# A change to a kernel

A Trainium2 kernel in Tile. Each change is traced through the code before it is run; then its result is given, and at the end why.

## The inputs

From the reference program:

~~~python
kernel_name = 'mk_gnn_resnorm_d4_gnn_r8_44db38'
~~~

The reference program's inputs, by name, type and shape:

~~~text
x: float32 [6250, 128]
src: int32 [100000]
dst: int32 [100000]
edge_attr_128: float32 [100000, 128]
edge_type_3: int32 [100000]
edge_weight: float32 [100000]
L0_gnn_u: float32 [64, 128]
L0_gnn_W0: float32 [128, 384]
L0_gnn_b0: float32 [128]
L0_gnn_W1: float32 [128, 128]
L0_gnn_b1: float32 [128]
L0_gnn_W2: float32 [128, 128]
L0_gnn_b2: float32 [128]
L0_gnn_g0: float32 [128]
L0_gnn_bt0: float32 [128]
L0_gnn_g1: float32 [128]
L0_gnn_bt1: float32 [128]
L0_gnn_g2: float32 [128]
L0_gnn_bt2: float32 [128]
L1_gnn_W: float32 [128, 128]
L1_gnn_b: float32 [128]
L2_gnn_Wmsg: float32 [3, 256, 128]
L2_gnn_bmsg: float32 [3, 128]
L2_gnn_Wupd: float32 [256, 128]
L2_gnn_bupd: float32 [128]
L2_gnn_gamma: float32 [128]
L2_gnn_beta: float32 [128]
L3_gnn_W: float32 [128, 128]
L3_gnn_b: float32 [128]
L3_gnn_gamma: float32 [128]
L3_gnn_beta: float32 [128]
~~~

## The kernel

This version passes the check below. Parts that the changes do not touch are left out, as marked.

~~~python
import math
from contextlib import ExitStack
import concourse.bass as bass
import concourse.tile as tile
from concourse import mybir
from concourse._compat import with_exitstack
from concourse.masks import make_identity
F32 = mybir.dt.float32
F16 = mybir.dt.float16
BF16 = mybir.dt.bfloat16
I32 = mybir.dt.int32
AF = mybir.ActivationFunctionType
OP = mybir.AluOpType
AX = mybir.AxisListType
N, E, D = 6250, 100000, 128
NW = 49
NP = NW * 128
NB = 13
# ... lines 19 to 22 left out
NBD, CB, NCH = 23, 34, 782
# ... lines 24 to 41 left out
def window(c0, c1, sg=6.0, pad=3):
    lo = int(math.floor(quant(128.0 * c0 / E, -sg))) - pad
    hi = int(math.ceil(quant(128.0 * c1 / E, sg))) + pad + 1
    return max(lo, 0), min(hi, NP)
WIN = [window(c, c + 1) for c in range(NCH)]
# ... lines 47 to 82 left out
SPILL = (("six", 1, I32), ("yix", 1, I32), ("dh", 1, F16), ("dl", 1, F32), ("wt", 1, F32), ("sta", 5, F16))
class Gnn:
# ... lines 85 to 88 left out
    def setup(self):
# ... lines 90 to 92 left out
        make_identity(nc, self.ident)
        ws = ExitStack()
        wt = ws.enter_context(tc.tile_pool(name="wtmp", bufs=1))
        def load(name, src, shape, pool=c):
            t = pool.tile(shape, F32, name=name)
            nc.scalar.dma_start(t, src)
            return t
        def col(name, src):
            return load(name, src.rearrange("(d o) -> d o", o=1), [128, 1])
        def row(name, src):
            return load(name, src.rearrange("(o d) -> o d", o=1), [1, 128])
        def brow(name, src):
            return load(name, bass.AP(tensor=src.tensor, offset=src.offset, ap=[[0, 128], [1, 128]]), [128, 128])
        w0 = load("w0", a["L0_gnn_W0"], [128, 384], wt)
        w1 = load("w1", a["L0_gnn_W1"], [128, 128], wt)
        w2 = load("w2", a["L0_gnn_W2"], [128, 128], wt)
        l1w = load("l1w", a["L1_gnn_W"], [128, 128], wt)
        u0 = col("u0", a["L0_gnn_u"][0])
        self.l0b = [col(f"l0b{i}", a[f"L0_gnn_b{i}"]) for i in range(3)]
        self.l0g = [col(f"l0g{i}", a[f"L0_gnn_g{i}"]) for i in range(3)]
        self.l0t = [col(f"l0t{i}", a[f"L0_gnn_bt{i}"]) for i in range(3)]
        self.l1b = brow("l1b", a["L1_gnn_b"])
        wm = load("wm", a["L2_gnn_Wmsg"].rearrange("t (k d) h -> d t k h", k=2), [128, 3, 2, 128], wt)
        bm = load("bm", a["L2_gnn_bmsg"].rearrange("t h -> h t"), [128, 3])
        wu = load("wu", a["L2_gnn_Wupd"].rearrange("(k d) h -> d k h", k=2), [128, 2, 128], wt)
        self.l2gam = brow("l2gam", a["L2_gnn_gamma"])
        self.l2bet = brow("l2bet", a["L2_gnn_beta"])
        self.l3w = load("l3w", a["L3_gnn_W"], [128, 128])
        self.l3b = col("l3b", a["L3_gnn_b"])
        self.l3g = col("l3g", a["L3_gnn_gamma"])
        self.l3t = col("l3t", a["L3_gnn_beta"])
        with tc.tile_pool(name="wps", bufs=2, space=bass.MemoryType.PSUM) as ps:
            def tr(name, src, pool=c):
                p = ps.tile([128, 128], F32, name="wtr")
                nc.tensor.transpose(p, src, self.ident)
                t = pool.tile([128, 128], F32, name=name)
                nc.scalar.copy(t, p)
                return t
            self.w0a = tr("w0a", w0[:, 0:128])
            self.w0b = tr("w0b", w0[:, 128:256])
            w0c = tr("w0c", w0[:, 256:384], wt)
            self.w12 = [tr("w1t", w1), tr("w2t", w2)]
            self.l1wt = tr("l1wt", l1w)
            p = ps.tile([128, 128], F32, name="wtr")
            nc.tensor.matmul(p[:, 0:1], w0c, u0, start=True, stop=True)
            self.b0 = c.tile([128, 1], F32, name="b0")
            nc.vector.tensor_add(self.b0, p[:, 0:1], self.l0b[0])
            self.m2 = c.tile([128, 3, 128], F32, name="m2")
            self.p2 = c.tile([128, 4, 128], F32, name="p2")
            nc.vector.tensor_copy(self.p2[:, 0, :], wu[:, 0, :])
            for t in range(3):
                for k, dst in ((0, self.m2[:, t, :]), (1, self.p2[:, 1 + t, :])):
                    wmt = tr(f"wmt{t}{k}", wm[:, t, k, :], wt)
                    p = ps.tile([128, 128], F32, name="wtr")
                    nc.tensor.matmul(p, wmt, wu[:, 1, :], start=True, stop=True)
                    nc.scalar.copy(dst, p)
            b2 = wt.tile([1, 4, 128], F32, name="b2")
            nc.sync.dma_start(b2[:, 0, :], a["L2_gnn_bupd"].rearrange("(o d) -> o d", o=1))
            for t in range(3):
                p = ps.tile([128, 128], F32, name="wtr")
# ... lines 153 to 166 stand in the diff
        self.st = c.tile([128, NW, NST], F32, name="st")
        self.bns = [c.tile([128, NB, 6], F32, name=f"bns{i}") for i in range(4)]
        self.f3 = c.tile([128, NW, 3], F32, name="f3")
        self.dvd = self.dram.tile([1, NP], F32, name="dvd")
        self.bad = c.tile([128, 64], F32, name="bad")
        self.nbad = 0
        self.nc.vector.memset(self.bad, 0.0)
    def load_x(self, pool):
        nc, a = self.nc, self.a
        self.xn = pool.tile([128, NW, 128], F32, name="xn")
        nc.vector.memset(self.xn[:, NW - 1, :], 0.0)
        nc.scalar.dma_start(self.xn[:, 0:NW - 1, :], a["x"][0:128 * (NW - 1)].rearrange("(w p) d -> p w d", p=128))
        nc.scalar.dma_start(self.xn[0:N - 128 * (NW - 1), NW - 1, :], a["x"][128 * (NW - 1):N])
    def x_block(self, wk, b, bufs=2):
        nc, a = self.nc, self.a
        k = min(4, NW - 4 * b)
        t = wk.tile([128, 4, 128], F32, name="xb", bufs=bufs)
        if b < NB - 1:
            nc.sync.dma_start(t, self.rows_ap(a["x"], b, k))
        else:
            nc.vector.memset(t[:, 0, :], 0.0)
            nc.sync.dma_start(t[0:N - 512 * b, 0, :], a["x"][512 * b:N])
        return t[:, 0:k, :]
    def transpose_block(self, ps, wk, b, bufs=2, x=None):
        nc = self.nc
        k = min(4, NW - 4 * b)
        if x is None:
            x = self.xn[:, 4 * b:4 * b + k, :]
        p = ps.tile([128, 512], F32, name="xtr", bufs=1)
        for j in range(k):
            nc.tensor.transpose(p[:, 128 * j:128 * j + 128], x[:, j, :], self.ident)
        t = wk.tile([128, 512], F32, name="xt", bufs=bufs)
        nc.scalar.copy(t[:, 0:128 * k], p[:, 0:128 * k])
        return t
    def bcast(self, p, col, b):
        for j in range(min(4, NW - 4 * b)):
            self.nc.tensor.transpose(p[:, 128 * j:128 * j + 128],
                                     col[:, 4 * b + j:4 * b + j + 1].to_broadcast([128, 128]), self.ident)
    def ln(self, wk, dst, y, k, act=False):
        nc = self.nc
        s = wk.tile([128, 4, 6], F32, name="lns")
        mv = wk.tile([128, 4, 2], F32, name="lnm")
        for j in range(k):
            nc.vector.bn_stats(s[:, j, :], y[:, j, :])
        for j in range(k):
            nc.vector.bn_aggr(mv[:, j, :], s[:, j, :])
        r = wk.tile([128, 4], F32, name="lnr")
        nc.vector.tensor_scalar(r[:, 0:k], mv[:, 0:k, 1], EPS, None, op0=OP.add)
        nc.scalar.activation(r[:, 0:k], r[:, 0:k], AF.Sqrt)
        nc.vector.reciprocal(r[:, 0:k], r[:, 0:k])
        if act:
            nc.vector.scalar_tensor_tensor(mv[:, 0:k, 0], mv[:, 0:k, 0], -1.0, r[:, 0:k], op0=OP.mult, op1=OP.mult)
        for j in range(k):
            if act:
                nc.scalar.activation(dst[:, j, :], y[:, j, :], AF.Identity, bias=mv[:, j, 0:1], scale=r[:, j:j + 1])
            else:
                nc.vector.tensor_scalar(dst[:, j, :], y[:, j, :], mv[:, j, 0:1], r[:, j:j + 1],
                                        op0=OP.subtract, op1=OP.mult)
    def rows_ap(self, d, b, k):
        return d[512 * b:512 * b + 128 * k].rearrange("(j p) d -> p j d", p=128)
    def stats_block(self, wk, b):
        nc = self.nc
        k = min(4, NW - 4 * b)
        s = slice(4 * b, 4 * b + k)
        st, f3 = self.st[:, s], self.f3[:, s]
        nc.vector.tensor_scalar(st[:, :, 5], st[:, :, 0], 1.0, None, op0=OP.max)
        nc.vector.tensor_copy(st[:, :, 11], st[:, :, 5])
        nc.vector.tensor_scalar(st[:, :, 10], st[:, :, 5], SX, None, op0=OP.mult)
        nc.vector.reciprocal(st[:, :, 5], st[:, :, 5])
        nc.vector.tensor_mul(f3, st[:, :, 1:4], st[:, :, 5:6].to_broadcast([128, k, 3]))
        nc.vector.tensor_scalar(st[:, :, 6], st[:, :, 4], 1.0, None, op0=OP.add)
        m = wk.tile([128, 2, 4], F32, name="dm")
        nc.vector.tensor_scalar(m[:, 0, :k], st[:, :, 6], 0.0, None, op0=OP.is_gt)
        nc.vector.tensor_scalar(m[:, 1, :k], m[:, 0, :k], -1.0, 1.0, op0=OP.mult, op1=OP.add)
        nc.vector.tensor_mul(st[:, :, 6], st[:, :, 6], m[:, 0, :k])
        nc.vector.tensor_add(st[:, :, 6], st[:, :, 6], m[:, 1, :k])
        nc.scalar.activation(st[:, :, 6], st[:, :, 6], AF.Sqrt)
        nc.vector.reciprocal(st[:, :, 6], st[:, :, 6])
        nc.vector.tensor_mul(st[:, :, 6], st[:, :, 6], m[:, 0, :k])
        nc.vector.tensor_scalar(st[:, :, 8], st[:, :, 5], 1.0 / SX, None, op0=OP.mult)
        nc.vector.tensor_scalar(st[:, :, 9], st[:, :, 5], 1.0 / SY, None, op0=OP.mult)
    def node_l1(self, ps, wk, b, acc, cs, cd):
        nc = self.nc
        k = min(4, NW - 4 * b)
        x = self.xn[:, 4 * b:4 * b + k, :]
        for j in range(k):
            xs = wk.tile([128, 128], F32, name="n1x")
            nc.scalar.activation(xs, x[:, j, :], AF.Copy, scale=self.st[:, 4 * b + j, cd:cd + 1])
            nc.tensor.matmul(acc[:, 128 * j:128 * j + 128], xs, self.ident, start=False, stop=(j == k - 1),
                             skip_group_check=True)
        ag = wk.tile([128, 512], F32, name="ag")
        nc.scalar.copy(ag[:, 0:128 * k], acc[:, 0:128 * k])
        q = ps.tile([128, 4, 128], F32, name="n1", bufs=1)
        y = wk.tile([128, 4, 128], F32, name="n1y")
        for j in range(k):
            nc.tensor.matmul(q[:, j, :], ag[:, 128 * j:128 * j + 128], self.l1wt, start=True, stop=True)
        for j in range(k):
            nc.vector.scalar_tensor_tensor(y[:, j, :], q[:, j, :], self.st[:, 4 * b + j, cs:cs + 1], self.l1b,
                                           op0=OP.mult, op1=OP.add)
        nc.vector.scalar_tensor_tensor(y[:, 0:k], y[:, 0:k], 0.0, x, op0=OP.max, op1=OP.add)
        self.ln(wk, x, y, k, act=True)
    def node_l2(self, ps, wk, b, q, sc, xt):
        nc = self.nc
        k = min(4, NW - 4 * b)
        y = wk.tile([128, 4, 128], F32, name="n2y")
        for j in range(k):
            nc.scalar.activation(y[:, j, :], q[:, j, :], AF.Copy, scale=self.st[:, 4 * b + j, sc:sc + 1])
# ... lines 274 to 281 stand in the diff
                                               y[:, j, :], op0=OP.mult, op1=OP.add)
        self.ln(wk, y, y, k, act=True)
        gb = self.l2gam[:, None, :].to_broadcast([128, k, 128])
        bb = self.l2bet[:, None, :].to_broadcast([128, k, 128])
        nc.vector.tensor_mul(y[:, 0:k], y[:, 0:k], gb)
        nc.vector.tensor_add(y[:, 0:k], y[:, 0:k], bb)
        nc.scalar.activation(y[:, 0:k], y[:, 0:k], AF.Gelu)
        xb = self.xn[:, 4 * b:4 * b + k, :]
        nc.vector.scalar_tensor_tensor(y[:, 0:k], xb, 2.0, y[:, 0:k], op0=OP.mult, op1=OP.add)
        self.ln(wk, xb, y, k, act=True)
    def turn(self, ps, wk, b, agg):
        q = ps.tile([128, 4, 128], F32, name="n2q", bufs=1)
        for j in range(min(4, NW - 4 * b)):
            self.nc.tensor.transpose(q[:, j, :], agg[:, 128 * j:128 * j + 128], self.ident)
        return q
    def dinv_row(self, ps, wk):
        nc = self.nc
        p = ps.tile([128, 512], F32, name="xtr", bufs=1)
        nc.tensor.transpose(p[0:NW, 0:128], self.st[:, :, 6], self.ident)
        t = wk.tile([NW, 128], F32, name="dvt", bufs=1)
        nc.scalar.copy(t, p[0:NW, 0:128])
        nc.sync.dma_start(self.dvd.rearrange("o (w p) -> (o w) p", p=128), t)
    def store_x3(self, z, b, k, d):
        nc = self.nc
        for j in range(k):
            nc.scalar.activation(z[:, j, :], self.xn[:, 4 * b + j, :], AF.Copy, scale=self.st[:, 4 * b + j, 6:7])
        nc.sync.dma_start(self.rows_ap(d, b, k), z[:, 0:k])
    def node_l3(self, ps, wk, b, agg, h):
        nc = self.nc
        w = min(512, NP - 512 * b)
        z = wk.tile([128, 512], F32, name="n3z")
        dv = wk.tile([128, 512], F32, name="n3dv")
        nc.sync.dma_start(dv[:, :w], bass.AP(tensor=self.dvd.tensor, offset=self.dvd.offset + 512 * b, ap=[[0, 128], [1, w]]))
        nc.vector.tensor_mul(z[:, :w], agg[:, :w], dv[:, :w])
        p = ps.tile([128, 512], F32, name="n3", bufs=1)
        nc.tensor.matmul(p[:, :w], self.l3w, z[:, :w], start=True, stop=True)
        self.mlp_relu(b, h, p, self.l3b, 3)
    def finish_l3(self, h):
        nc, tc = self.nc, self.tc
        with tc.tile_pool(name="f3p", bufs=2, space=bass.MemoryType.PSUM) as ps, tc.tile_pool(name="f3w", bufs=2) as wk:
            sc = self.bn_scale(wk, self.bns[3], self.l3g, self.l3t)
            def done(wk, b, k):
                if b < NB - 1:
                    nc.sync.dma_start(self.rows_ap(self.out, b, k), self.xn[:, 4 * b:4 * b + k, :])
                else:
                    nc.sync.dma_start(self.out[512 * b:N], self.xn[0:N - 512 * b, 4 * b, :])
            self.bn_out(ps, wk, h, sc, done)
    def token(self, i):
        self.tok.append(i.ins)
    def pace(self, i):
        k = int(self.npace * PACE)
        self.npace += 1
        if k < len(self.tok):
            self.tc.add_manual_dep(i.ins, self.tok[k].name, NOSYNC, reason="pace")
    def check(self, wk, v, bound, op):
        nc = self.nc
        p, f = v.shape
        t = wk.tile([128, 128], F32, name="ck")
        if isinstance(bound, float):
            nc.vector.tensor_scalar(t[:p, :f], v, bound, None, op0=op)
# ... lines 342 to 345 left out
    def front(self, sc):
# ... lines 347 to 357 left out
        nc.vector.tensor_scalar(pf[:, 2:3], pf[:, 2:3], 128.0, None, op0=OP.mult)
# ... lines 359 to 376 left out
        nc.vector.tensor_scalar(self.wsb, pf[0:NW, 0:1], float(LROW), None, op0=OP.mult)
# ... lines 378 to 394 left out
    def front_group(self, g, wk, ps):
# ... lines 396 to 418 left out
        nc.vector.scalar_tensor_tensor(f[:R, 5], f[:R, 2], float(NP), f[:R, 0], op0=OP.mult, op1=OP.add)
# ... lines 420 to 454 left out
        nc.scalar.copy(one["wt"][:, 0:R], pw)
        nc.scalar.activation(sta[:, 0:R, 3], pw, AF.Copy, scale=SWT)
        nc.vector.scalar_tensor_tensor(sta[:, 0:R, 4], pw, SWT, sta[:, 0:R, 3], op0=OP.mult, op1=OP.subtract)
        for n, k, dt in SPILL:
            nc.sync.dma_start(self.spill[n][:, sl, :], o[n][:, 0:R, :])
        if nd > 0:
            Dv = self.VD.rearrange("p c v i -> p v c i")[:, :, r0 // 2:(r0 + nd) // 2, :]
            nc.vector.tensor_scalar(db[:, :nd], db[:, :nd], 0.0, TW - 1.0, op0=OP.max, op1=OP.min)
            nc.vector.scalar_tensor_tensor(Dv[:, 0], pr(ty[:, :nd]), TW, pr(db[:, :nd]), op0=OP.mult, op1=OP.add)
# ... lines 464 to 517 left out
    def sort_back(self, b, w, ps, oh, sl, ix):
# ... lines 519 to 521 left out
        for h0 in range(0, CB // 2, 6):
# ... lines 523 to 528 left out
            for v in range(NV):
                src = self.V[:, :, v] if v < 2 else self.VD[:, :, v - 2]
                self.token(nc.vector.tensor_tensor(pv[:, 0:n, v], oh[:, h0:h1],
                                                   src[:, 17 * b + h0:17 * b + h1, None, :].to_broadcast([128, n, NW, 2]),
                                                   op=OP.mult))
# ... lines 534 to 538 left out
        if b < B1:
# ... lines 540 to 548 left out
            nc.vector.scalar_tensor_tensor(cl[:, 1, 0:NW], gt[:, 2], -TW, cs[:, 2], op0=OP.mult, op1=OP.add)
            if b < B2:
                nc.vector.scalar_tensor_tensor(gt[:, 2], cs[:, 2], 0.0, gt[:, 0], op0=OP.is_gt, op1=OP.subtract)
                nc.vector.tensor_sub(gt[:, 3], gt[:, 0], gt[:, 1])
                nc.vector.scalar_tensor_tensor(self.celle[:, b, 0:NW], gt[:, 3], 65536.0, gt[:, 2], op0=OP.mult, op1=OP.add)
# ... lines 554 to 556 left out
        nc.vector.tensor_scalar(L[:, 0], cs[:, 0], 0.0, float(4352 * 128 * b), op0=OP.is_gt, op1=OP.mult)
        nc.vector.scalar_tensor_tensor(L[:, 1], cs[:, 0], 2048.0, cs[:, 1], op0=OP.mult, op1=OP.add)
        self.token(nc.vector.tensor_add(L[:, 0], L[:, 0], L[:, 1]))
        lp = ce[:, 256:384]
# ... lines 561 to 565 left out
    def load_level(self, r, w, ps, w48=None):
# ... lines 567 to 584 left out
        nc.vector.tensor_scalar(f[:, 0:n], Li[:, 1, 0:n], 0.0, 1000.0, op0=OP.is_equal, op1=OP.mult)
# ... lines 586 to 589 left out
    def l0_group(self, first_group, rs, wss, w, ps, after=None):
        nc, a = self.nc, self.a
        for t0 in range(0, len(wss), 3):
            k = min(3, len(wss) - t0)
            acc = ps.tile([128, 3, 130], F32, name="acc")
            first = True
            for j in range(k):
                ws = wss[t0 + j]
                oh = {}
                for q in range(0, len(rs), 4):
# ... lines 600 to 607 left out
                    for i in range(n):
# ... lines 609 to 613 left out
                        nc.tensor.matmul(acc[:, j, 0:129], o[:, i // 2, :, i % 2], g[:, 0:129], start=first, stop=(r == rs[-1]),
# ... lines 615 to 617 left out
            if first_group:
                nc.scalar.copy(d, acc[:, 0:k, 0:129])
            else:
                nc.vector.tensor_add(d, d, acc[:, 0:k, 0:129])
            if after is not None:
                after(wss[t0] + k)
    def l0(self, xs, srt, h1):
        nc, tc = self.nc, self.tc
        with tc.tile_pool(name="gat", bufs=2) as w, ExitStack() as pst:
# ... lines 627 to 708 left out
    def mlp_rest(self, h, done, xsrc=None):
        nc, tc = self.nc, self.tc
        with tc.tile_pool(name="n0p", bufs=2, space=bass.MemoryType.PSUM) as ps, tc.tile_pool(name="n0w", bufs=2) as wk:
            for l in range(2):
                sc = self.bn_scale(wk, self.bns[l], self.l0g[l], self.l0t[l])
                ws = wk.tile([128, 128], F32, name="n0ws", bufs=1)
                nc.vector.tensor_scalar(ws, self.w12[l], sc[:, 0:1], None, op0=OP.mult)
# ... lines 716 to 726 left out
    def bn_out(self, ps, wk, h, sc, done, xsrc=None):
# ... lines 728 to 740 left out
    def store_hl(self, hl, d, b, k):
# ... lines 742 to 745 left out
        nc.vector.scalar_tensor_tensor(t[:, :, 1, :], x, SX, t[:, :, 0, :], op0=OP.mult, op1=OP.subtract)
        if d is not None:
            nc.sync.dma_start(self.rows_ap(d, b, k), t.rearrange("p j h d -> p j (h d)"))
    def build(self):
# ... lines 750 to 752 left out
        for ks in KGROUPS:
            specs = [("t", X1, F16, self.at), ("e", X2, I32, self.ae), ("w", X3, F32, self.aw)]
            span = spans(ks)
            for w0 in range(0, NW, WB):
# ... lines 757 to 776 left out
                for nm, nb, dt, dst in specs:
                    for b in span:
# ... lines 779 to 781 left out
                        for m in self.masks(nm, b):
                            l = hot[b]
                            if m is not None:
# ... lines 785 to 790 left out
                                else:
                                    self.pace(nc.vector.tensor_tensor(l[:, 0:w2], hot[b][:, 0:w2],
                                                                      pv(m)[:, :, None, :].to_broadcast([128, w2, 128, 2]),
                                                                      op=OP.mult))
# ... lines 795 to 803 left out
                                stage = self.bst.tile([128, 1024], F32, name="bs", bufs=5).bitcast(dt)
                                stage = stage.rearrange("p (j n) -> p j n", n=512)
                            p = ps.tile([128, 512], F32, name="bA")
                            for i, (b, x0, x1, l) in enumerate(todo):
                                o = x0 - span[b][0]
                                nc.tensor.matmul(p[:, x0 - 512 * k:x1 - 512 * k], l[:, j // 2, :, j % 2],
                                                 rhs[b][:, j // 2, o:o + x1 - x0, j % 2], start=(i == 0),
                                                 stop=(i == len(todo) - 1), skip_group_check=True)
                            nc.scalar.activation(stage[:, j % J, 0:nco], p[:, 0:nco], AF.Copy,
                                                 scale=1.0 / SWT if nm == "w" else 1.0)
                            if j % J == J - 1 or j == wn - 1:
                                j0 = j - j % J
                                nc.sync.dma_start(dst[k][:, w0 + j0:w0 + j + 1, :], stage[:, 0:j + 1 - j0, 0:nco])
    def masks(self, nm, b):
        if nm == "t":
            return [None]
        if nm == "e":
            return [self.celle[:, b]]
        return [(self.cellf[:, b] if b < BA else self.cellw[:, b - BA])[:, i] for i in range(2)]
    def stats(self, ps, wk, b, parts):
        nc = self.nc
        sta = ps.tile([128, 512], F32, name="lsta", bufs=1)
        nc.tensor.matmul(sta, self.zero16[:, 0:128], self.zero16, start=True, stop=False, skip_group_check=True)
        cs = [c for c in range(NCH) if touch(c, b)]
        for i in range(0, len(cs), 2):
            for c, o in zip(cs[i:i + 2], self.hot2(wk, cs[i:i + 2], "o2h")):
                lo, hi = WIN[c]
                x0, x1 = max(lo, 512 * b), min(hi, 512 * b + 512)
                if x0 < x1:
                    nc.tensor.matmul(sta[0:5, x0 - 512 * b:x1 - 512 * b], self.sta[:, c, :], o[:, x0 - lo:x1 - lo],
                                     start=False, stop=False, skip_group_check=True)
            if i * parts // len(cs) != (i + 2) * parts // len(cs):
                yield
        self.take_stats(ps, wk, b, sta)
    def hot2(self, wk, cs, name="o2"):
        nc = self.nc
        w = max(WIN[c][1] - WIN[c][0] for c in cs)
        o = wk.tile([128, 176, 2], F16, name=name, bufs=4)
        n = len(cs)
        nc.vector.tensor_tensor(o[:, 0:w, 0:n], self.iop[:, 0:w, 0:n],
                                self.dh[:, None, cs[0]:cs[0] + n].to_broadcast([128, w, n]), op=OP.is_equal)
        return [o[:, :, i] for i in range(n)]
    def layer(self, l):
        nc, tc = self.nc, self.tc
        ix = self.yix if l == 2 else self.six
        table = {1: self.t1d, 2: self.t2d, 3: self.t3d}[l]
        X = {1: X1, 2: X2, 3: X3}[l]
        c0 = min(c for c in range(NCH) if WIN[c][1] > X)
        kd = blocks(X)
        WG = 7
        with tc.tile_pool(name="lw", bufs=2, reuse_waits="tile") as wk, \
                tc.tile_pool(name="lp", bufs=1, space=bass.MemoryType.PSUM, reuse_waits="tile") as ps:
            if l == 3:
                h = self.hl2.rearrange("p a b c -> p (a b c)").bitcast(F32)
                zero = wk.tile([128, 512], F32, name="z32", bufs=1)
                nc.vector.memset(zero, 0.0)
            else:
                zero = self.zero16
            tails = {b: [c for c in range(c0, NCH) if touch(c, b)] if 512 * b + 512 > X else [] for b in range(NB)}
            acc, dfin, known, cur = {}, set(), set(), [()]
# ... lines 864 to 870 stand in the diff
                return acc[b]
            def finish(b, q=None):
                k = min(4, NW - 4 * b)
                if l == 3:
                    for j in range(k):
                        nc.tensor.matmul(acc[b][:, 128 * j:128 * j + 128], self.z3[:, 4 * b + j, :], self.ident,
                                         start=False, stop=False, skip_group_check=True)
                    self.node_l3(ps, wk, b, acc[b], h)
                    return
                if l == 1:
                    self.node_l1(ps, wk, b, acc[b], 8, 10)
                    self.store_hl(self.hl2, None, b, k)
                    self.y_block(ps, wk, b)
                else:
                    if q is None:
                        ag = wk.tile([128, 512], F32, name="ag")
                        nc.scalar.copy(ag[:, 0:128 * k], acc[b][:, 0:128 * k])
                        q = self.turn(ps, wk, b, ag)
                    xt = wk.tile([128, 512], F32, name="xt", bufs=2)
                    nc.sync.dma_start(xt[:, 0:128 * k], self.x2t[:, 512 * b:512 * b + 128 * k])
                    self.node_l2(ps, wk, b, q, 9, xt)
                    self.store_x3(self.z3[:, 4 * b:4 * b + k], b, k, self.t3d)
            def dense(b):
                n = cols(X, b)
                q = None
                if l == 2:
                    S = [ps.tile([128, 512], F32, name=f"lS{v}", bufs=1) for v in range(3)]
                else:
                    A = bank(b)
                st = cur[0] = self.stats(ps, wk, b, NW // WG) if l == 1 else iter(())
                for w0 in range(0, NW, WG):
                    next(st, None)
                    if l == 2:
                        t = wk.tile([128, WG, 512], F16, name="dat")
                        nc.sync.dma_start(t[:, :, 0:n], self.at[b][:, w0:w0 + WG, 0:n])
                        e = wk.tile([128, WG, 512], I32, name="dae")
                        nc.sync.dma_start(e[:, :, 0:n], self.ae[b][:, w0:w0 + WG, :])
                        eh = e.rearrange("p w n -> p (w n)").bitcast(F16).rearrange("p (w n h) -> p w n h", w=WG, h=2)
                    elif l == 1:
                        t = wk.tile([128, WG, 512], F16, name="dat", bufs=3)
                        nc.sync.dma_start(t[:, :, 0:n], self.at[b][:, w0:w0 + WG, :])
                    else:
                        t = wk.tile([128, WG, 512], F32, name="daw", bufs=3)
                        nc.sync.dma_start(t[:, :, 0:n], self.aw[b][:, w0:w0 + WG, :])
                    for j in range(WG):
                        ws = w0 + j
                        if l == 3:
                            nc.tensor.matmul(A[:, 0:n], self.z3[:, ws, :], t[:, j, 0:n],
                                             start=(ws == 0 and not tails[b]), stop=False, skip_group_check=True)
                        elif l == 1:
                            for p in range(2):
                                nc.tensor.matmul(A[:, 0:n], self.hl1[:, ws, p, :], t[:, j, 0:n],
                                                 start=(ws == 0 and p == 0 and not tails[b]), stop=False, skip_group_check=True)
                        else:
                            for p in range(2):
                                for v in range(3):
                                    m = t[:, j, 0:n] if v == 0 else eh[:, j, 0:n, v - 1]
                                    nc.tensor.matmul(S[v][:, 0:n], self.hl2[:, ws, p, :], m, start=(ws == 0 and p == 0),
                                                     stop=(ws == NW - 1 and p == 1))
                    yield
                if l == 2:
                    sv = []
                    for v in range(3):
                        sv.append(wk.tile([128, 512], F32, name="sv", bufs=3))
                        nc.scalar.activation(sv[v][:, 0:n], S[v][:, 0:n], AF.Copy, scale=SY / SX * (1.0 if v == 0 else 2.0 ** 24))
                    if tails[b]:
                        for v in range(3):
                            nc.tensor.matmul(bank(b)[:, 0:n], self.ms[:, v, :], sv[v][:, 0:n], start=False, stop=False,
                                             skip_group_check=True)
                    else:
                        q = ps.tile([128, 4, 128], F32, name="n2q", bufs=1)
                        for j in range(n // 128):
                            for v in range(3):
                                nc.tensor.matmul(q[:, j, :], sv[v][:, 128 * j:128 * j + 128], self.ms[:, v, :],
                                                 start=(v == 0), stop=(v == 2))
                for _ in st:
                    pass
                dfin.add(b)
# ... lines 949 to 955 stand in the diff
            nt = NCH - c0
            fin = [b for b in range(NB) if tails[b]]
            for i, c in enumerate(range(c0, NCH)):
                lo, hi = WIN[c]
                if l < 3:
                    g = wk.tile([128, 256], F16, name="tg", bufs=12)
                else:
                    g = wk.tile([128, 128], F32, name="tg3", bufs=12)
                nc.gpsimd.indirect_dma_start(out=g, out_offset=None, in_=table,
                                             in_offset=bass.IndirectOffsetOnAxis(ap=ix[:, c:c + 1], axis=0))
                if l < 3:
                    if i % 2 == 0:
                        pair = self.hot2(wk, list(range(c, min(NCH, c + 2))))
                    o = pair[i % 2]
                    parts = [g[:, 0:128], g[:, 128:256]]
                else:
                    o = wk.tile([128, 256], F32, name="to3", bufs=4)
                    nc.vector.tensor_scalar(o[:, 0:hi - lo], self.iof[:, 0:hi - lo], self.dl[:, c:c + 1],
                                            self.wt[:, c:c + 1], op0=OP.is_equal, op1=OP.mult)
                    parts = [g]
                for b in range(max(lo, X // 512 * 512) // 512, (hi - 1) // 512 + 1):
                    x0, x1 = max(lo, 512 * b, X), min(hi, 512 * b + 512)
                    for part in parts:
                        if x0 < x1:
                            nc.tensor.matmul(bank(b)[:, x0 - 512 * b:x1 - 512 * b], part, o[:, x0 - lo:x1 - lo],
                                             start=False, stop=False, skip_group_check=True)
                while done * nt < (i + 1) * steps and next(gen, None) is None and done < steps:
                    done += 1
                for b in list(fin):
                    if l == 1 and b >= kd and b not in known and touch(c, b):
                        known.add(b)
                        for _ in cur[0]:
                            pass
                        for _ in self.stats(ps, wk, b, 1):
                            pass
                    if tails[b][-1] <= c and (b >= kd or b in dfin):
                        fin.remove(b)
                        finish(b)
            for _ in gen:
                pass
            for b in fin:
                finish(b)
            if l == 1:
                self.dinv_row(ps, wk)
        if l == 3:
            self.finish_l3(h)
    def take_stats(self, ps, wk, b, sta):
        nc = self.nc
        k = min(4, NW - 4 * b)
        t = wk.tile([8, 512], F32, name="tst")
        nc.scalar.copy(t[0:5], sta[0:5])
        p = ps.tile([128, 4, 8], F32, name="xtr", bufs=1)
        for j in range(k):
            nc.tensor.transpose(p[:, j, 0:5], t[0:5, 128 * j:128 * j + 128], self.ident[0:5, 0:5])
        s = self.st[:, 4 * b:4 * b + k]
        nc.vector.tensor_copy(s[:, :, 1:4], p[:, 0:k, 0:3])
        nc.vector.tensor_add(s[:, :, 0], s[:, :, 1], s[:, :, 2])
        nc.vector.tensor_add(s[:, :, 0], s[:, :, 0], s[:, :, 3])
        t2 = wk.tile([128, 4, 2], F32, name="tst2")
        nc.vector.tensor_copy(t2[:, 0:k], p[:, 0:k, 3:5])
        nc.vector.tensor_add(s[:, :, 4], t2[:, 0:k, 0], t2[:, 0:k, 1])
        nc.vector.tensor_scalar(s[:, :, 4], s[:, :, 4], 1.0 / SWT, None, op0=OP.mult)
        self.stats_block(wk, b)
    def y_block(self, ps, wk, b):
        nc = self.nc
        k = min(4, NW - 4 * b)
        xt = self.transpose_block(ps, wk, b)
        nc.sync.dma_start(self.x2t[:, 512 * b:512 * b + 128 * k], xt[:, 0:128 * k])
        for j in range(k):
# ... lines 1025 to 1029 left out
            nc.vector.scalar_tensor_tensor(t[:, :, 1, :], p, SY, t[:, :, 0, :], op0=OP.mult, op1=OP.subtract)
            nc.sync.dma_start(self.t2d.rearrange("(t n) d -> n t d", t=3)[n0:n0 + 128],
                              t.rearrange("p t h d -> p t (h d)"))
    def fast(self):
# ... lines 1034 to 1040 left out
        self.aw = [dr.tile([128, NW, cols(X3, k)], F32, name=f"aw{k}") for k in range(blocks(X3))]
        with tc.tile_pool(name="fc", bufs=1) as self.fc:
            flat = self.fc.tile([128, NW * 129], F32, name="flat")
            self.S = flat.rearrange("p (w d) -> p w d", d=129)
            self.flat = flat[:, 0:NP]
            self.xn = self.flat.rearrange("p (w d) -> p w d", d=128)
            self.ms = self.fc.tile([128, 3, 128], F32, name="ms")
            nc.vector.tensor_copy(self.ms[:, 0], self.m2[:, 2])
            for t in range(2):
                nc.vector.tensor_sub(self.ms[:, 1 + t], self.m2[:, t], self.m2[:, 2])
            srt = ExitStack()
            self.front(srt.enter_context(tc.tile_pool(name="sc", bufs=1, side="right")))
            h1 = ExitStack()
            xs = ExitStack()
            with tc.tile_pool(name="l0s", bufs=1) as sp, tc.tile_pool(name="bst", bufs=2) as self.bst, \
                    tc.tile_pool(name="bw", bufs=1) as bw, \
                    tc.tile_pool(name="bp", bufs=2, space=bass.MemoryType.PSUM) as self.bp:
                self.bw = [bw]
                self.eix = sp.tile([128, NW, NLEV], I32, name="eix")
                self.cell = sp.tile([128, B1, 2, NW + 1], F16, name="cell")
                self.cellw = sp.tile([128, B3 - BA, 2, NW + 1], F16, name="cellw")
                self.cellf = sp.tile([128, BA, 2, NW + 1], F32, name="cellf")
                nc.vector.memset(self.cellw[:, :, :, NW:NW + 1], 0.0)
                nc.vector.memset(self.cellf[:, :, :, NW:NW + 1], 0.0)
                self.celle = sp.tile([128, B2, NW + 1], BF16, name="celle")
                nc.vector.memset(self.cell[:, :, :, NW:NW + 1], 0.0)
                nc.vector.memset(self.celle[:, :, NW:NW + 1], 0.0)
                self.G = sp.tile([128, NG, 132], F32, name="G")
                self.slv = sp.tile([128, NW, NLEV + 1], F16, name="slv")
                nc.vector.memset(self.slv, 0.0)
                self.ng = 0
                nc.vector.memset(self.G[:, :, 128:129], 1.0)
                self.l0(xs, srt, h1)
                self.build()
                xs.close()
                self.open_l1(h1)
                self.mlp_rest(self.flat, lambda wk, b, k: self.store_hl(self.hl1, self.t1d, b, k), self.x_block)
            with h1, tc.tile_pool(name="hp", bufs=1) as self.hp:
                self.hl2 = self.hp.tile([128, NW, 2, 128], F16, name="hl2")
                for l in (1, 2, 3):
                    if self.stop == l:
                        break
                    self.layer(l)
                if self.stop:
                    for b in range(NB):
                        if b < NB - 1:
                            nc.sync.dma_start(self.rows_ap(self.out, b, 4), self.xn[:, 4 * b:4 * b + 4, :])
                        else:
                            nc.sync.dma_start(self.out[512 * b:N], self.xn[0:N - 512 * b, 4 * b, :])
    def guard(self):
        nc, tc = self.nc, self.tc
        with tc.tile_pool(name="gdp", bufs=1, space=bass.MemoryType.PSUM) as ps, tc.tile_pool(name="gdw", bufs=1) as wk:
            sq = wk.tile([128, 3, 128], F32, name="gdq")
            nc.scalar.activation(sq, self.m2, AF.Square)
            p = ps.tile([1, 512], F32, name="gdp")
            one = wk.tile([128, 1], F32, name="gd1")
            nc.vector.memset(one, 1.0)
            nc.tensor.matmul(p[:, 0:384], one, sq, start=True, stop=True)
            s = wk.tile([1, 512], F32, name="gds")
            nc.vector.tensor_copy(s[:, 0:384], p[:, 0:384])
# ... lines 1101 to 1107 stand in the diff
            r = wk.tile([128, 1], F32, name="gdr")
            nc.vector.tensor_reduce(r, self.bad, axis=AX.X, op=OP.max)
            p = ps.tile([1, 512], F32, name="gdp")
            nc.tensor.matmul(p[:, 0:1], r, one, start=True, stop=True)
            fi = wk.tile([1, 1], I32, name="gdi")
            nc.vector.tensor_copy(fi, p[:, 0:1])
            rv = nc.values_load(fi[0:1, 0:1], min_val=0, max_val=128)
        return rv
    def gen_agg(self, dst, M, seg, lhs, nper=1):
        nc, tc = self.nc, self.tc
        HB = 7
        with tc.tile_pool(name="gc", bufs=1) as gc, tc.tile_pool(name="gk", bufs=2) as gk, \
                tc.tile_pool(name="gp", bufs=1, space=bass.MemoryType.PSUM) as gp:
            zero = gc.tile([128, 512], F32, name="gz")
            nc.vector.memset(zero, 0.0)
            io = gc.tile([128, 512 * HB], F32, name="gio")
            for half in range(2):
                n0 = 512 * HB * half
                nb = min(HB, NB - HB * half)
                W = 512 * nb
                nc.gpsimd.iota(io, pattern=[[1, 512 * HB]], base=n0, channel_multiplier=0,
                               allow_small_or_imprecise_dtypes=True)
                acc = gp.tile([128, HB, 512], F32, name="gacc")
                for b in range(nb):
                    nc.tensor.matmul(acc[:, b, :], zero[:, 0:128], zero, start=True, stop=False, skip_group_check=True)
                def body(e0, rows, per):
                    sg = gk.tile([128, UN], I32, name="gsg")
                    nc.sync.dma_start(sg[:rows, :per], seg[bass.ds(e0, rows * per)].rearrange("(p u) -> p u", u=per))
                    sf = gk.tile([128, UN], F32, name="gsf")
                    nc.vector.tensor_copy(sf[:rows, :per], sg[:rows, :per])
                    get = lhs(gk, e0, rows, per)
                    for u in range(per):
                        l = get(u)
                        oh = gk.tile([128, 512 * HB], F32, name="goh")
                        nc.vector.tensor_scalar(oh[:rows, :W], io[:rows, :W], sf[:rows, u:u + 1], None, op0=OP.is_equal)
                        for b in range(nb):
                            nc.tensor.matmul(acc[:M, b, :], l, oh[:rows, 512 * b:512 * b + 512],
                                             start=False, stop=False, skip_group_check=True)
                with tc.For_i(0, CH * 128, 128 * UN) as e0:
                    body(e0, 128, UN)
                body(CH * 128, ET, 1)
                for b in range(nb):
                    w = min(512, NP - n0 - 512 * b)
                    nc.scalar.copy(dst[:M, n0 + 512 * b:n0 + 512 * b + w], acc[:M, b, :w])
    def lhs_rows(self, src):
        nc = self.nc
        def f(gk, e0, rows, per):
            t = gk.tile([128, UN, 128], F32, name="grow")
            nc.sync.dma_start(t[:rows, :per, :], src[bass.ds(e0, rows * per)].rearrange("(p u) d -> p u d", u=per))
            return lambda u: t[:rows, u, :]
        return f
    def lhs_ones(self):
        nc = self.nc
        def f(gk, e0, rows, per):
            t = gk.tile([128, 8], F32, name="gone")
            nc.vector.memset(t, 1.0)
            return lambda u: t[:rows, 0:1]
        return f
    def ld(self, gk, name, src, e0, rows, per, dt):
        t = gk.tile([128, UN], dt, name=name)
# ... lines 1168 to 1183 left out
    def lhs_gather(self, table, typed=False, weighted=False):
        nc, a = self.nc, self.a
        def f(gk, e0, rows, per):
            ix = self.ld(gk, "gix", a["src"], e0, rows, per, I32)
            if typed:
# ... lines 1189 to 1193 left out
                nc.vector.scalar_tensor_tensor(ix[:rows, :per], tf[:rows, 0, :per], float(NP), tf[:rows, 1, :per],
                                               op0=OP.mult, op1=OP.add)
# ... lines 1196 to 1198 left out
            def get(u):
                nc.gpsimd.indirect_dma_start(out=t[:rows, u, :], out_offset=None, in_=table,
                                             in_offset=bass.IndirectOffsetOnAxis(ap=ix[:rows, u:u + 1], axis=0))
                if weighted:
                    nc.vector.tensor_scalar(t[:rows, u, :], t[:rows, u, :], w[:rows, u:u + 1], None, op0=OP.mult)
# ... lines 1204 to 1206 left out
    def general(self):
# ... lines 1208 to 1211 left out
        with tc.tile_pool(name="gagg", bufs=1) as ga:
# ... lines 1213 to 1218 left out
            with tc.tile_pool(name="gsw", bufs=2) as wk:
                for b in range(NB):
                    self.stats_block(wk, b)
                with tc.tile_pool(name="gdr", bufs=1, space=bass.MemoryType.PSUM) as ps:
# ... lines 1223 to 1228 left out
            with tc.tile_pool(name="gnh", bufs=1) as hp:
                h = hp.tile([128, NP], F32, name="h0")
                with tc.tile_pool(name="gnp", bufs=2, space=bass.MemoryType.PSUM) as ps, tc.tile_pool(name="gnw", bufs=2) as wk:
# ... lines 1232 to 1239 left out
            with tc.tile_pool(name="gnp", bufs=2, space=bass.MemoryType.PSUM) as ps, tc.tile_pool(name="gnw", bufs=2) as wk:
                for b in range(NB):
                    acc = ps.tile([128, 512], F32, name="gac")
                    nc.tensor.matmul(acc[:, 0:blk(b).shape[1]], self.ident, blk(b), start=True, stop=False, skip_group_check=True)
                    self.node_l1(ps, wk, b, acc, 5, 11)
# ... lines 1245 to 1254 left out
            with tc.tile_pool(name="gnp", bufs=2, space=bass.MemoryType.PSUM) as ps, tc.tile_pool(name="gnw", bufs=2) as wk:
# ... lines 1256 to 1260 left out
            with tc.tile_pool(name="gnh", bufs=1) as hp:
                h = hp.tile([128, NP], F32, name="h3")
                with tc.tile_pool(name="gnp", bufs=2, space=bass.MemoryType.PSUM) as ps, tc.tile_pool(name="gnw", bufs=2) as wk:
# ... lines 1264 to 1275 left out
    def rows_to_cols(self, agg, m, c0):
        nc = self.nc
        with self.tc.tile_pool(name="rtc", bufs=2, space=bass.MemoryType.PSUM) as ps:
# ... lines 1279 to 1329 left out
~~~

## The check

Each version is built for the chip and then run in the instruction-level simulator with its race detector on. The run must end, and the outputs must be finite and agree with the reference within bounds. A version can fail by a data race, a semaphore race, a deadlock, NaN or inf, wrong values, a read of memory that it has not written, or a refusal by the build. The simulator fills memory that was never written with NaN and refuses most reads of bytes that still belong to an earlier tile. Tile gives a tile its slot at its first write; tiles of one tag take their slots in the order in which the code first writes them, while other ready work may be reordered; a deadlock over slots is found when the kernel is built.

## Change 1, to the kernel above

~~~diff
--- before.py
+++ after.py
@@ -153,14 +153,15 @@
                 nc.tensor.matmul(p[0:1, :], bm[:, t:t + 1], wu[:, 1, :], start=True, stop=True)
                 nc.scalar.copy(b2[:, 1 + t, :], p[0:1, :])
             b2 = b2.rearrange("o t d -> o (t d)")
-            self.b2 = c.tile([1, 2, 512], F16, name="b2h")
-            nc.vector.tensor_copy(self.b2[:, 0], b2)
+            self.b2 = c.tile([2, 640], F16, name="b2h")
+            row = wt.tile([1, 640], F16, name="b2r")
             lo = wt.tile([1, 512], F32, name="b2l")
-            nc.vector.tensor_sub(lo, b2, self.b2[:, 0])
-            nc.vector.tensor_scalar(self.b2[:, 1], lo, 2048.0, None, op0=OP.mult)
-            self.one2 = c.tile([1, 2, 128], F16, name="one2")
-            nc.vector.memset(self.one2[:, 0], 1.0)
-            nc.vector.memset(self.one2[:, 1], 1.0 / 2048.0)
+            nc.vector.memset(row[:, 512:640], 1.0 / 2048.0)
+            nc.vector.memset(self.b2[0:1, 512:640], 1.0)
+            nc.vector.tensor_copy(self.b2[0:1, 0:512], b2)
+            nc.vector.tensor_sub(lo, b2, self.b2[0:1, 0:512])
+            nc.vector.tensor_scalar(row[:, 0:512], lo, 2048.0, None, op0=OP.mult)
+            nc.sync.dma_start(self.b2[1:2], row)
         ws.close()
     def alloc_state(self):
         c = self.const
@@ -274,8 +275,7 @@
         for j in range(k):
             p = ps.tile([128, 4, 128], F32, name="n2a")
             nc.tensor.matmul(p, xt[:, 128 * j:128 * j + 128], self.p2, start=True, stop=False)
-            for h in range(2):
-                nc.tensor.matmul(p, self.one2[:, h], self.b2[:, h], start=False, stop=(h == 1))
+            nc.tensor.matmul(p, self.b2[:, 512:640], self.b2[:, 0:512], start=False, stop=True)
             nc.vector.tensor_add(y[:, j, :], y[:, j, :], p[:, 0, :])
             for t in range(3):
                 nc.vector.scalar_tensor_tensor(y[:, j, :], p[:, 1 + t, :], self.f3[:, 4 * b + j, t:t + 1],
@@ -864,7 +864,7 @@
             def bank(b):
                 if b not in acc:
                     if tails[b]:
-                        acc[b] = ps.tile([128, 512], F32, name="lacc", bufs=2)
+                        acc[b] = ps.tile([128, 512], F32, name="lacc", bufs=2 if l == 1 else 3)
                         nc.tensor.matmul(acc[b], zero[:, 0:128], zero, start=True, stop=False, skip_group_check=True)
                     else:
                         acc[b] = ps.tile([128, 512], F32, name="ld", bufs=2)
@@ -949,7 +949,7 @@
                 if not tails[b]:
                     finish(b, q)
                 yield
-            dorder = sorted(range(kd), key=lambda b: 0 if l == 1 and b == 0 else 1 if tails[b] else 2)
+            dorder = sorted(range(kd), key=lambda b: 0 if b == 0 else 1 if tails[b] else 2)
             steps = (NW // WG + 1) * kd
             gen = (x for b in dorder for x in dense(b))
             done = 0
@@ -1101,7 +1101,7 @@
             v = wk.tile([1, 384], F32, name="gdv")
             nc.vector.tensor_scalar(v, s[:, 0:384], 300.0, None, op0=OP.is_gt)
             nc.vector.tensor_reduce(self.bad[0:1, 63:64], v, axis=AX.X, op=OP.max)
-            nc.scalar.activation(s, self.b2[:, 0], AF.Square)
+            nc.scalar.activation(s, self.b2[0:1, 0:512], AF.Square)
             v = wk.tile([1, 512], F32, name="gdb")
             nc.vector.tensor_scalar(v, s, 1e6, None, op0=OP.is_gt)
             nc.vector.tensor_reduce(self.bad[0:1, 62:63], v, axis=AX.X, op=OP.max)
~~~

### Trace

1. The diff, in order:
   - Setup: `self.b2` goes from [1, 2, 512] to [2, 640] F16 in the constant pool. `self.one2` disappears. A new `row` [1, 640] F16 is taken from `wt`, and a sync DMA fills partition 1.
   - `node_l2`: two K=1 matmuls into `n2a` become one K=2 matmul.
   - `bank`: `lacc` takes 3 PSUM slots when l is 2 or 3, and 2 when l is 1.
   - `dorder`: block 0 goes first for every layer.
   - `guard`: the Square input is `self.b2[0:1, 0:512]`.

2. Who writes each byte of `self.b2`?
   - Partition 0, columns 512:640, is set by `memset(self.b2[0:1, 512:640], 1.0)`. Columns 0:512 come from `tensor_copy(self.b2[0:1, 0:512], b2)`.
   - Partition 1, columns 0:640, comes from `dma_start(self.b2[1:2], row)`.
   - `row` gets 512:640 from its memset and 0:512 from the `tensor_scalar` on `lo`.
   - Together 2 × 640 elements are covered. No engine writes at start partition 1; only the DMA does. Source and destination are both F16, so the HWDGE queue performs no cast. Shapes [1, 640] and [1, 640] agree.

3. Does `ws.close()` directly after the DMA free `row` too early? The DMA is a recorded reader of `row`, and the tile's release depends on all accessors, so a later pool over those bytes waits for the DMA. The write to `self.b2[1:2]` is likewise a tracked write, which the K=2 matmul must wait for. `b2` and `lo` in the same pool were already read by VectorE up to this point. Closed.

4. Does the local name `row` break the helper `def row(name, src)`? The printed setup calls `load`, `col` and `brow` before this point, and none of them calls `row`. After the assignment only `row[...]` and the DMA use it. Whether lines 90 to 92 matter is moot, since they precede the definition. Closed.

5. Values. The old group added 1.0·hi + (1/2048)·(2048·lo).
   - The new one has lhsT `self.b2[:, 512:640]` of [2, 128], row 0 all 1.0 and row 1 all 1/2048. Its rhs `self.b2[:, 0:512]` is [2, 512], row 0 hi and row 1 2048·lo.
   - lhsT.T @ rhs is hi + lo in all 128 output rows. 1/2048 = 2^-11 is exact in F16. `lo` is still b2 minus the rounded hi, because the copy into partition 0 precedes the subtraction and is a tracked dependency.

6. Legality of that matmul. Both operands start at partition 0 and are F16, K is 2, and the output `p` is [128, 512] fp32, one 2 KiB bank. The group opens with `start=True` from `self.p2`, whose write covers all 128 partitions × 512 columns, so its bits are set everywhere. The second matmul has `start=False, stop=True` and adds. The Trainium skill's PSUM page says an unflagged matmul adds where the bit is set. MATMULs start and complete in program order, and both row extents begin at row 0. Closed.

7. Removed names. The printed uses of `self.one2` were its two memsets and the old loop; all are gone. The other printed reader of `self.b2` is `guard`: `s` is [1, 512] and `self.b2[0:1, 0:512]` is [1, 512]. It reads hi as before, and partition 1 stays out of the read. Left-out lines could name `one2`, but no printed line does. Space: per partition the constants fall from 2048 + 512 to 1280 bytes, and `wt` gains 1280 bytes during setup only.

8. PSUM banks for l == 2 in pool `lp` (bufs=1).
   - `lacc` 3, `lS0`, `lS1`, `lS2` 3, `n2q` 1 (shared by `turn` and `dense`), `n2a` 1. That makes 8.
   - Can `ld` also appear? `A = bank(b)` is in the `else` of `if l == 2`. The other calls are under `if tails[b]` in `dense` and in the tail loop under `x0 < x1`. There x0 ≥ X, so x1 > X requires 512b+512 > X, and the touched chunk puts b in a non-empty tails list. So `ld` is never made in layer 2.
   - `xtr`, `n1` and `lsta` belong to layer 1. The total is exactly the 8 banks.

9. Could another PSUM pool be open around it? `bp` is closed with its `with` before `hp` opens, and `wps` and `n0p` are scoped. Layer 1 has `lacc` 2, `ld` 2, `lsta`, `xtr`, `n1` = 7 plus whatever `y_block` takes for its `p`, unchanged. `open_l1` is left out; nothing printed indicates PSUM there. Layer 3 has `lacc` 3, `ld` 2, `n3` 1 = 6, and `f3p` opens after `lp` closes. It fits.

10. Dense order for l = 2, 3. Let kd be the dense block count.
   - If X is inside block kd-1, the old order was kd-1, 0, 1, …; the new one is 0, kd-1, 1, …. Each `dense` yields 7 + 1 = 8 times, matching `NW // WG + 1`. `dfin` receives kd-1 on the 16th `next` instead of the 8th.
   - Until then `lacc` of kd-1 stays open, because `finish` demands `b in dfin` when b < kd. X is among left-out lines, so how far the tail loop gets is not computable.

11. Does that hold-up deadlock over slots? A chunk is 128 edges, or on average 128·6250/100000 = 8 nodes. The windows fit the `o2` width of 176, so one window touches at most two blocks.
   - First trips: bank kd-1 opens, slot A. At the boundary kd opens, slot B. Near 512(kd+1) the chunk window touches kd and kd+1: slot C.
   - When the last chunk touching kd passes, `tails[b][-1] <= c and b >= kd` emits `finish(kd)`, freeing B. Block kd+2 first appears about 512 nodes after kd+1 did, more than a 176-wide window, so `finish(kd)` already stands earlier in the code. kd+2 takes B.
   - A middle trip holds kd-1 plus two neighbours, three in all. The slot comes from the free pool at first write, so holding A does not block B's reuse. Were slots strictly rotated, kd+2 would need A; the scheduler description speaks of a free pool.

12. Do the held waits cycle elsewhere? `dense(0)` in layer 2 takes `n2q` after its `lS` evacuations and calls `finish(0, q)` before yielding, so a tail `finish` cannot take `n2q` in between. `sv` has three slots, all read in that trip. `dense(kd-1)` needs `lS`, freed by block 0's ScalarE reads. None waits for `lacc` beyond its own bank.

13. Does the earlier `finish(0)` overwrite input still needed? In layer 2 it writes `xn` block 0 and `z3` columns of block 0; dense matmuls read `hl2`, `at` and `ae`, not `xn`. Early `finish` calls for b ≥ kd already happened amid the dense work. In layer 3 `h` lies over `hl2`, read only in layer 2, while dense reads `z3`. `x2t` for block 0 was stored in layer 1 as a tracked DRAM write. Per-block sums only change their place in time.

14. Forecast. No certain fault stands. The riskiest new condition is the extended life of the kd-1 bank; `bufs=2 if l == 1 else 3` closes it together with the `finish` condition, at exactly 8 banks. The riskiest new access is the K=2 read of partition 1, which `nc.sync.dma_start(self.b2[1:2], row)` writes in full. The remaining doubt is slot choice and unseen constants. The version should pass.

Verdict before the run: it passes the check (chance of passing: 85 in 100).

### Result

The version passed the check.

## Why change 1 passed

A near version deadlocked:

~~~text
DeadlockException: Deadlock detected!
Tile lacc_28935 (needed by I-28936, InstMatmult from kernel.py::868) is waiting for a slot of tag 'lacc' (without tag= or offset=, a tile's tag is its name) of pool 'lp' (bufs=2); all of that tag's slots are held by lacc_27858, lacc_28231.
Tile xt_29878 (needed by I-29879, InstDMACopy from kernel.py::890) is waiting for a slot of tag 'xt' (without tag= or offset=, a tile's tag is its name) of pool 'lw' (bufs=2); all of that tag's slots are held by xt_29164, xt_29614.
[cut]
~~~

From that version to this one:

~~~diff
--- before.py
+++ after.py
@@ -865,5 +865,5 @@
                 if b not in acc:
                     if tails[b]:
-                        acc[b] = ps.tile([128, 512], F32, name="lacc", bufs=2)
+                        acc[b] = ps.tile([128, 512], F32, name="lacc", bufs=2 if l == 1 else 3)
                         nc.tensor.matmul(acc[b], zero[:, 0:128], zero, start=True, stop=False, skip_group_check=True)
                     else:
~~~

The weak place is layer 2, where `dorder` now puts block 0 ahead of block kd-1. `finish(b)` needs `b in dfin` when b < kd, and kd-1 enters `dfin` on the 16th `next`, so its `lacc` bank stays open while the tail loop moves on. A window straddling kd and kd+1 then needs two more banks, three in all. `bufs=2 if l == 1 else 3` supplies them. Layer 2 then has 3 `lacc`, 3 `lS`, `n2q` and `n2a`: exactly the eight PSUM banks that the Trainium skill's PSUM page gives.

The near version differs only in that line. Its message shows the zeroing `InstMatmult` I-28936 of a third `lacc` waiting while two tiles hold both slots. The holders are likely kd-1 and kd: kd is finished only after the straddling chunks. The waiting `xt` is filled by a DMA, likely `finish`'s load from `self.x2t`, which only layer 2 has. Whether `xt` is part of the cycle or only waits behind it is not shown. The deciding rule, a slot taken at first write and kept until release, comes from the checker's description and the message. That deadlock was found at build, so nothing reached a chip.

The trace in hindsight. The forecast was right. Steps 10 and 11 decided it: dense kd-1 ends on the 16th `next`, and kd-1 plus two straddled neighbours make three banks. Step 8's eight banks recount correctly. Steps 10 and 11 rest on X2 and X3, which are left out; step 13 rests on the unprinted allocation of `self.z3`. Step 11 left slot choice as a doubt; the pass settles that three slots suffice in this build. It also settles the doubts about `self.one2` in left-out lines and about space. Step 12 named no `xt` wait, though `xt` appears in the near version's deadlock. How the K=2 matmul behaves on a chip is not run.

To carry over. When a change reorders work so that an accumulator's finish comes later, count the tiles of its tag open at once at a window straddling two blocks, and compare with `bufs` and the eight PSUM banks.
